# A change to a kernel

A Trainium2 kernel in raw Bass. Each change is traced through the code before it is run; then its result is given, and at the end why.

## The inputs

From the reference program:

~~~python
kernel_name = 'mk_vit_tower_d1_tok_img1024_r4_0c5a11'
~~~

The reference program's inputs, by name, type and shape:

~~~text
x: float32 [16, 3, 96, 96]
L0_tok_weight: float32 [256, 768]
L0_tok_class_token: float32 [1, 1, 256]
L0_tok_pos_embedding: float32 [1, 1, 256]
L0_attn_Wqkv: float32 [256, 768]
L0_attn_Wout: float32 [256, 256]
L0_attn_bout: float32 [256]
L0_ffn_w_q: float32 [256, 512]
L0_ffn_w_k: float32 [256, 512]
L0_ffn_w_gate: float32 [256, 64]
L0_ffn_value_experts: float32 [8, 8, 256, 64]
L0_ffn_output_experts: float32 [8, 8, 64, 256]
~~~

## The kernel

This version passes the check below. Parts that the changes do not touch are left out, as marked.

~~~python
from contextlib import ExitStack
import numpy as np
import concourse.bass as bass
from concourse import mybir
from concourse.alu_op_type import AluOpType as ALU
ACT = mybir.ActivationFunctionType
AX = mybir.AxisListType.X
F32 = mybir.dt.float32
F32R = mybir.dt.float32r
BF16 = mybir.dt.bfloat16
U8 = mybir.dt.uint8
P = 128
B, CH, IMG, PATCH = 16, 3, 96, 16
# ... lines 14 to 19 stand in the diff
DC = DIN // P
T = B * S
GI = 3
G = -(-B // GI)
R = GI * S
RL = -(-R // 16) * 16
# ... lines 26 to 31 stand in the diff
JP = 4
RT = 2
JS = JP // RT
BI = 4
NB = B // BI
UN = KC * BI
NH2, DH2, NE = 8, 64, 8
C2 = NH2 // 2
QR = DH2 + S
# ... lines 41 to 45 left out
TI = [range(t * P // S, (min((t + 1) * P, T) - 1) // S + 1) for t in range(NT)]
TI_MAX = max(len(i) for i in TI)
# ... lines 48 to 53 left out
for _n, _k in (("ident", 128), ("cos", S), ("sin", S), ("par", 4 + JS), ("keep", S), ("cbias", S),
# ... lines 55 to 58 left out
def shape_constants():
# ... lines 60 to 64 left out
    i = ((r % DH1) // 2).astype(np.float32)
    theta = np.power(np.float32(10000.0), np.float32(-2.0) * (i - np.float32(1.0)) / np.float32(DH1))
# ... lines 67 to 69 left out
    scale2 = DH2 ** -0.5
    put("par", np.stack([(r // DH1) % 2 == 0, (r // DH1) % 2 == 1, (r < DH2) * scale2, (r >= DH2) * scale2]
                    + [r // 32 % JS == j for j in range(JS)], 1))
    k2 = np.arange(S)
    key = r % DH2
    put("keep", ((key < S)[:, None] & (key[:, None] <= k2[None, :])).astype(np.float32))
    put("cbias", np.where((k2[None, :] > (r % DH2)[:, None]) & (r % DH2 < S)[:, None], -BIG, 0.0).astype(np.float32))
    put("blk2", ((key < S)[:, None] & ((r // DH2)[:, None] == np.arange(32)[None, :] // DH1)).astype(np.float32))
# ... lines 78 to 92 left out
def vit_block(nc, x, tokw, vecs, consts, wqkv, wout, w2, ve, oe, mask_rows, out):
    with ExitStack() as ctx:
        def sem(name):
            return ctx.enter_context(nc.semaphore(name))
        def sbuf(stack, name, shape, dt=F32, side="left"):
            return stack.enter_context(nc.sbuf_tensor(name, shape, dt, side=side))
        cst = sbuf(ctx, "cst", [P, NCONST])
        ident_bf = sbuf(ctx, "ident_bf", [P, P], BF16)
        gate_sel = sbuf(ctx, "gate_sel", [NH2 * NE, NH2, DH2], F32R)
        ones = sbuf(ctx, "ones", [P, P])
        half_neg = sbuf(ctx, "half_neg", [P, GI])
        h = sbuf(ctx, "h", [R, G, D])
        W2C = 2 * NH2 * DH2 + NH2 * NE
        w2s = ExitStack()
        w2hi = sbuf(w2s, "w2hi", [P, KC, W2C], F32R, "right")
        w2lo = sbuf(w2s, "w2lo", [P, KC, W2C], F32R, "right")
        NVR = 2
        veraw = sbuf(ctx, "veraw", [P, NVR, KC, NH2 * DH2])
        vehi = sbuf(ctx, "vehi", [P, NVR, KC, NH2 * DH2], F32R)
        velo = sbuf(ctx, "velo", [P, NVR, KC, NH2 * DH2], F32R)
        stat6 = sbuf(ctx, "stat6", [R, 2, 6])
        mv = sbuf(ctx, "mv", [R, 2, G, 2])
        lnv = sbuf(ctx, "lnv", [R, 2, G])
        rstd = sbuf(ctx, "rstd", [R, 2, G])
        xhat = sbuf(ctx, "xhat", [R, 2, D])
        first = ExitStack()
# ... lines 119 to 130 stand in the diff
        NQB = 3
        qb = sbuf(tok, "qb", [R, NQB, DIN], BF16)
        NQT = 4
        qT = sbuf(tok, "qT", [P, NQT, DC, R + 1], BF16)
# ... lines 135 to 137 left out
        wqraw = sbuf(tok, "wqraw", [P, NW, KC, D])
# ... lines 139 to 141 left out
        msq = sbuf(tok, "msq", [R, G])
        rrms = sbuf(tok, "rrms", [R, G])
        amc = sbuf(tok, "amc", [R, G])
        iam = sbuf(tok, "iam", [R, G])
# ... lines 146 to 167 stand in the diff
        x2hi = sbuf(ctx, "x2hi", [P, KC, TP], F32R)
        x2lo = sbuf(ctx, "x2lo", [P, KC, TP], F32R)
        h1T = sbuf(last, "h1T", [P, KC, TP])
        ez = sbuf(last, "ez", [P, NT, NH2 * NE])
# ... lines 172 to 181 left out
        sc = sbuf(last, "sc", [QR, 2, C2 * GI, S])
        pe2 = sbuf(last, "pe2", [QR, 2, C2 * GI, S])
        mx2 = sbuf(last, "mx2", [QR, 2, C2 * GI])
        sm2 = sbuf(last, "sm2", [QR, 2, C2 * GI])
        rs2 = sbuf(last, "rs2", [QR, 2, C2 * GI])
        prob = sbuf(last, "prob", [QR, C2, T])
        ptb = sbuf(last, "ptb", [P, NT, NH2, TI_MAX, S])
        yo = sbuf(last, "yo", [P, KC, 2, HALF])
        qk = ExitStack()
        q2 = sbuf(qk, "q2", [P, C2, T])
        k2 = sbuf(qk, "k2", [P, C2, T])
        qk.close()
        NOR, NOE = 4, 2
        def oe_units(name, n, dt):
            return [sbuf(last, f"{name}{u}", [P, OEU, D], dt) for u in n]
        late = range(NOE, NOR)
        oeraw, oehi, oelo = oe_units("oeraw", [1], F32), oe_units("oehi", late, F32R), oe_units("oelo", late, F32R)
# ... lines 199 to 203 left out
        w2s.close()
        NGR = 3
        ot = sbuf(last, "ot", [P, T], F32, "right")
        oT = sbuf(last, "oT", [P, 2, 2, T], F32R, "right")
        gx = sbuf(last, "gx", [P, NGR, 2, 2, HALF], F32R, "right")
        ps = ctx.enter_context(nc.psum_tensor("ps", [P, 8, 512], F32))
# ... lines 210 to 212 left out
        ve_in = [sem(f"ve_in{e}") for e in range(NVR)]
        oe_in = [sem(f"oe_in{e}") for e in range(NOR)]
        mask_out = sem("mask_out")
        mask_in = [sem(f"mask_in{w}") for w in range(NMR)]
# ... lines 217 to 223 stand in the diff
            v2_ready oT_hi oThi_ready oTlo_ready g_ready main_ps oehi_ready oelo_ready acc_done out_ready qchain lnchain""".split()
        sm = {n: sem(n) for n in names}
        def cols(name, rows=P):
            a, b = _C[name]
            return cst[0:rows, a:b]
        def images(g):
            return min(GI, B - g * GI)
        def split3(pe, o, lhi, llo, rhi, rlo, start, stop):
            pe.matmul(o, llo, rhi, start=start, stop=False)
            pe.matmul(o, lhi, rlo, start=False, stop=False)
            return pe.matmul(o, lhi, rhi, start=False, stop=stop)
        NVI = 4
        NV = B // NVI
        def qk_set(hf, c):
            return [("qk", hf, c, kind) for kind in range(2)]
# ... lines 239 to 247 stand in the diff
            return RSTEPS * (len([j for j in PJ[:n] if j[0] == "qk"]) // 2) + 2
        QK2 = [(hf, c, kind) for hf in range(2) for c in range(C2) for kind in "kq"]
        PV_AT = 1
        PVB = [4 + 2 * ((c - 1) % 2) for c in range(C2)]
        NOP = (NB - 1) * BI * S // R
# ... lines 253 to 268 left out
        TILE_G = [TI[t][-1] // GI for t in range(NT)]
# ... lines 270 to 275 left out
        START = [("turn", 0), ("turn", 1), ("total", 0), ("bias", 0), ("turn", 2), ("embed", 0), ("turn", 3), ("embed", 1),
                 ("turn", 4), ("embed", 2), ("turn", 5), ("x", 0), ("embed", 3), ("x", 1), ("embed", 4), ("x", 2),
                 ("embed", 5), ("x", 3), ("job", 0), ("x", 4), ("job", 1), ("x", 5), ("job", 2), ("job", 3)]
        NSTART = len([w for w in START if w[0] == "job"])
        block = ctx.enter_context(nc.Block())
        @block.sync
        def _(sp):
# ... lines 283 to 295 left out
            sp.dma_start(w2raw[:], w2).then_inc(w2_in, 16)
# ... lines 297 to 309 left out
            def mask_load(w):
# ... lines 311 to 313 left out
                for p_ in range(2):
                    r0 = (2 * c + p_) * NE + e
                    sp.dma_start(maskb[p_ * DH2:(p_ + 1) * DH2, w % NMR],
                                 bcast(mask_rows[r0:r0 + MEU], 0, DH2)).then_inc(mask_in[w % NMR], 16)
# ... lines 318 to 339 left out
                for hf in range(2):
                    sp.wait_ge(sm["out_ready"], 2 * m + hf + 1)
                    sp.dma_start(out[m, :, hf], yo[:, m, hf]).then_inc(out_done, 16)
# ... lines 343 to 353 stand in the diff
                                   ALU.subtract).then_inc(sm["wqlo_ready"], 1)
            for g in range(G):
                pool.wait_ge(sm["sq_done"], g + 1)
                s_ = slice(g, g + 1)
# ... lines 358 to 363 stand in the diff
                pool.wait_ge(sm["w2hi_ready"], n + 1)
                part = slice(n % 2 * W2C // 2, (n % 2 + 1) * W2C // 2)
                pool.tensor_tensor(w2lo[:, n // 2, part], w2raw[:, n // 2, part], w2hi[:, n // 2, part].bitcast(F32),
                                   ALU.subtract).then_inc(sm["w2lo_ready"], 1)
# ... lines 368 to 373 left out
            for g in range(G - 1):
                if g < NW:
                    pool.wait_ge(sm["xhat_ready"], g + 1)
# ... lines 377 to 386 stand in the diff
            pool.wait_ge(sm["en_ready"], 2 * 2)
            w2_lo(0)
            pool.wait_ge(sm["en_ready"], 2 * 3)
# ... lines 390 to 393 left out
            def ve_lo(e):
# ... lines 395 to 397 left out
                pool.tensor_tensor(velo[:, e % NVR], veraw[:, e % NVR], vehi[:, e % NVR].bitcast(F32),
                                   ALU.subtract).then_inc(sm["velo_ready"], 1)
            for g in range(GI):
                rstd_of(1, g)
            pool.wait_ge(sm["x2lo_ready"], GI)
            ve_lo(0)
            for g in range(GI, G):
# ... lines 405 to 407 left out
            def less_max(g):
                k, n = g % 2, C2 * images(g)
                pool.wait_ge(sm["sc_ready"], g + 1)
                pool.tensor_tensor(sc[:, k, 0:n], sc[:, k, 0:n], bcast(mx2[:, k, 0:n], 2, S),
                                   ALU.subtract).then_inc(sm["sub_ready"], 1)
            def probabilities(g):
                k, ni = g % 2, images(g)
                n = C2 * ni
                pool.wait_ge(sm["rs_ready"], g + 1)
                pool.tensor_tensor(prob[:, :, g * R:g * R + ni * S].rearrange("p c (i s) -> p c i s", s=S),
                                   pe2[:, k, 0:n].rearrange("p (c i) s -> p c i s", c=C2),
                                   bcast(rs2[:, k, 0:n].rearrange("p (c i) -> p c i", c=C2), 3, S),
                                   ALU.mult).then_inc(sm["p2_ready"], 1)
            def oe_lo(u):
                pool.wait_ge(sm["oehi_ready"], u + 1)
                pool.tensor_tensor(oelo[u % NOR][:], oeraw[RAW[u]][:], oehi[u % NOR][:].bitcast(F32),
                                   ALU.subtract).then_inc(sm["oelo_ready"], 1)
            for n in range(NJ):
# ... lines 426 to 433 left out
                if n >= LAST:
                    e, t, h0, h1 = JOBS[n]
                    m, hs = TROWS[t], slice(h0, h1)
                    pool.wait_ge(sm["sel_ready"], n - NT + 1)
                    pool.tensor_tensor(v2[0:m, t, hs], v2[0:m, t, hs], bcast(gtop[0:m, t, hs], 2, DH2),
                                       ALU.mult).then_inc(sm["v2_ready"], 1)
        @block.scalar
        def _(act):
# ... lines 442 to 447 left out
            def round_up(g):
                act.wait_ge(sm["qpar"], g + 1)
                act.activation(xp[0:R, g], xp[0:R, g], ACT.Copy, bias=ROUND,
                               scale=qsc[:, g:g + 1]).then_inc(sm["yround_ready"], 1)
            def quantised_T(g):
                act.wait_ge(sm["qT_ps"], g + 1)
                if g >= NQT:
                    act.wait_ge(sm["proj_ps"], g - NQT + 1)
                src = ps[:, g % 2, :].bitcast(BF16)[:, 0:DC * (R + 1)].rearrange("p (c t) -> p c t", c=DC)
# ... lines 457 to 464 stand in the diff
                act.activation(wqhi[:, b], wqraw[:, b], ACT.Copy).then_inc(sm["wqhi_ready"], 1)
            def w2_hi(n):
                part = slice(n % 2 * W2C // 2, (n % 2 + 1) * W2C // 2)
                act.wait_ge(w2_in, 16)
                act.activation(w2hi[:, n // 2, part], w2raw[:, n // 2, part], ACT.Copy).then_inc(sm["w2hi_ready"], 1)
            def proj_read(n):
                what, a, c, kind = PJ[n]
                act.wait_ge(sm["proj1_ps"], n + 1)
                if what == "qk":
# ... lines 474 to 480 stand in the diff
                else:
                    if a == 0:
                        act.wait_ge(sm["vblk_zero"], 1)
                    for ii in range(2):
                        src = ps[DH2 * ii:DH2 * ii + S, PJB[n], :].rearrange("p (i a x) -> p i a x", a=2, x=P)
                        for p_ in range(2):
                            dst = vblk[DH2 * p_:DH2 * p_ + S, NVI * a + ii:NVI * (a + 1):2, :, p_]
                            ins = act.activation(dst, src[:, :, p_].rearrange("p i (h d) -> p i h d", d=DH1), ACT.Copy)
                ins.then_inc(sm["act_read"], 1)
            def bias_rows():
                act.wait_ge(sm["bias_ps"], 1)
                act.activation(biasb[:], ps[0:R, 7, :].rearrange("p (a d) -> p a d", a=2),
                               ACT.Copy).then_inc(sm["bias_sb"], 1)
# ... lines 494 to 503 left out
            act.activation(tern[:], tw[:], ACT.Copy, bias=-ROUND).then_inc(sm["tern_ready"], 1)
# ... lines 505 to 515 left out
            quantised_T(5)
            x1_hi(0)
            wq_hi(2)
            x1_hi(1)
# ... lines 520 to 530 stand in the diff
                if kind == 1 and b >= 1:
                    act.wait_ge(sm["den_ps"], b)
                for t in range(2):
                    act.wait_ge(sm["s_ps"], 4 * b + 2 * kind + t + 1)
                    src = ps[0:QR, 2 * t:2 * t + 2, 0:KC * 2 * JS * S]
                    if kind == 0:
                        dst = en[:, b % 2, t].rearrange("p r c i j s -> p r (c i j s)")
                    else:
# ... lines 539 to 561 stand in the diff
                    act.wait_ge(sm["ve_ps"], NT * (e - NVR + 1))
                act.activation(vehi[:, e % NVR], veraw[:, e % NVR], ACT.Copy).then_inc(sm["vehi_ready"], 1)
# ... lines 564 to 570 stand in the diff
            def x2_hi(g):
                act.wait_ge(sm["x2T_ps"], g + 1)
                src = ps[:, 2 + g % 2, 0:2 * KC * R].rearrange("p (a c t) -> p a c t", a=2, c=KC)
                act.activation(h1T[:, :, g * R:(g + 1) * R], src[:, 1], ACT.Copy)
                act.activation(x2hi[:, :, g * R:(g + 1) * R], src[:, 0], ACT.Copy).then_inc(sm["x2hi_ready"], 1)
            def exp_gate(t):
                act.wait_ge(sm["gate_ps"], t + 1)
                act.activation(ez[0:TROWS[t], t], ps[0:TROWS[t], t % 2, 0:NH2 * NE], ACT.Exp,
                               scale=-1.0).then_inc(sm["ez_ready"], 1)
            def qk2_evac(n):
                hf, c, kind = QK2[n]
                act.wait_ge(sm["qk2_ps"], n + 1)
                src, col = ps[:, 4 + n % 4, 0:HALF], slice(hf * HALF, (hf + 1) * HALF)
                if kind == "k":
                    act.activation(k2[:, c, col], src, ACT.Copy).then_inc(sm["qk2_ready"], 1)
                else:
                    act.activation(q2[:, c, col], src, ACT.Copy, scale=DH2 ** -0.5).then_inc(sm["qk2_ready"], 1)
            for kind, n in D_ORDER:
                if kind == "turn":
                    x2_hi(n)
                elif kind == "gate":
                    exp_gate(n)
                elif kind == "qk":
                    qk2_evac(n)
            def first_expert(g):
                act.wait_ge(sm["ve_ps"], g + 1)
                act.activation(v2[0:TROWS[g], g].rearrange("p a b -> p (a b)"), ps[0:TROWS[g], 4 + g % 4, :],
                               ACT.Copy).then_inc(sm["sel0_ready"], 1)
            def exp2(g):
# ... lines 600 to 602 left out
                n = C2 * images(g)
                act.activation(pe2[:, g % 2, 0:n], sc[:, g % 2, 0:n], ACT.Exp).then_inc(sm["e2_ready"], 1)
            def gmT_evac(g):
                act.wait_ge(sm["gmT_ps"], g + 1)
                act.activation(gmThi[:, g * P:g * P + TROWS[g]], ps[0:NH2 * NE, g % 2, 0:TROWS[g]],
                               ACT.Copy).then_inc(sm["gmThi_ready"], 1)
            def spread_p(t):
                m = TROWS[t]
                act.wait_ge(sm["pt_ps"], t + 1)
                src = ps[0:m, t % 2, :].rearrange("p (h s) -> p h s", h=NH2)[:, :, 0:S]
                for j in range(len(TI[t])):
                    ins = act.activation(ptb[0:m, t, :, j], src, ACT.Copy,
                                         scale=cols("blk", m)[:, t * TI_MAX + j:t * TI_MAX + j + 1])
                ins.then_inc(sm["ptb_ready"], 1)
            def oe_hi(u):
# ... lines 618 to 620 left out
                act.activation(oehi[u % NOR][:], oeraw[RAW[u]][:], ACT.Copy).then_inc(sm["oehi_ready"], 1)
# ... lines 622 to 625 left out
            for n in range(2 * C2):
                c, hf = n // 2, n % 2
                act.wait_ge(sm["gateb_ps"], n + 1)
                act.activation(gateb[:, c, hf * HALF:(hf + 1) * HALF], ps[:, hf, 0:HALF],
                               ACT.Copy).then_inc(sm["gateb_ready"], 1)
# ... lines 631 to 639 left out
            def oT_hi(c):
# ... lines 641 to 643 left out
                act.activation(oT[:, c % 2, 0], ot[:], ACT.Copy).then_inc(sm["oThi_ready"], 1)
# ... lines 645 to 649 left out
        def _(dve):
# ... lines 651 to 659 left out
            def quant_scales(groups):
                def each(op):
                    for g in groups:
                        op(slice(g, g + 1)).then_inc(sm["qchain"], 1)
# ... lines 664 to 667 left out
                each(lambda s_: dve.tensor_scalar(amc[:, s_], amax[:, s_], rrms[:, s_], Q_EPS, ALU.mult, ALU.max))
                each(lambda s_: dve.reciprocal(iam[:, s_], amc[:, s_]))
                for g in groups:
                    s_ = slice(g, g + 1)
                    dve.scalar_tensor_tensor(out=qsc[:, s_], in0=rrms[:, s_], scalar=127.0, in1=iam[:, s_],
                                             op0=ALU.mult, op1=ALU.mult).then_inc(sm["qpar"], 1)
            def quantised(g):
# ... lines 675 to 677 left out
                dve.tensor_scalar(qb[:, g % NQB], xp[0:R, g], ROUND, 127.0, ALU.subtract,
# ... lines 679 to 684 left out
            def ln_apply(which, g):
# ... lines 686 to 689 left out
                dve.tensor_scalar(xhat[:, g % 2], h[:, g], mv[:, which, g, 0:1], rstd[:, which, g:g + 1],
                                  ALU.subtract, ALU.mult).then_inc(sm["xhat_ready"], 1)
            def embed(g):
# ... lines 693 to 695 left out
                    dve.wait_ge(sm["dqs_ready"], 1)
                step("h0_ready", dve.scalar_tensor_tensor(
                    out=h[:, g], in0=ps[0:R, 2 + g % 2, 0:D], scalar=dqs[:, g:g + 1], in1=biasb[:, 0],
                    op0=ALU.mult, op1=ALU.add))
# ... lines 700 to 708 stand in the diff
            quant_scales([0])
            absmax(1)
            quantised(0)
            quant_scales([1])
# ... lines 713 to 716 left out
            step("wscale", dve.tensor_scalar(small[:, 1:2], ps[:, 6, 0:1], 1.0 / (D * DIN), Q_EPS, ALU.mult, ALU.max))
            step("wscale", dve.reciprocal(small[:, 2:3], small[:, 1:2]))
            step("clip_t", dve.tensor_scalar(tw[:], tw[:], small[:, 2:3], 1.0, ALU.mult, ALU.min))
# ... lines 720 to 725 left out
            step("wscale", dve.tensor_scalar(small[:, 3:4], small[:, 1:2], 1.0 / 127.0, None, ALU.mult))
# ... lines 727 to 729 left out
            dve.tensor_scalar(dqs[:], amc[:], small[0:R, 3:4], None, ALU.mult).then_inc(sm["dqs_ready"], 1)
# ... lines 731 to 749 left out
            x1_lo(4)
            x1_lo(5)
            def rope(r):
# ... lines 753 to 785 stand in the diff
                if b:
                    dve.wait_ge(sm["yT_ready"], b)
                dve.wait_ge(sm["den_ps"], b + 1)
                dve.reciprocal(rden[:], ps[:, 5 + 2 * (b % 2), 0:UN * S]).then_inc(sm["rden_ready"], 1)
            def normalise(b):
                dve.wait_ge(sm["rden_ready"], b + 1)
                dve.wait_ge(sm["pv_ps"], b + 1)
                dve.tensor_tensor(yT[:, :, b * BI * S:(b + 1) * BI * S],
                                  ps[:, 4 + 2 * (b % 2), 0:UN * S].rearrange("p (c t) -> p c t", c=KC),
                                  rden[:].rearrange("p (c t) -> p c t", c=KC), ALU.mult).then_inc(sm["yT_ready"], 1)
# ... lines 796 to 808 left out
            def x2_lo(g):
                dve.wait_ge(sm["x2hi_ready"], g + 1)
                tc = slice(g * R, (g + 1) * R)
                dve.tensor_tensor(x2lo[:, :, tc], ps[:, 2 + g % 2, 0:KC * R].rearrange("p (c t) -> p c t", c=KC),
                                  x2hi[:, :, tc].bitcast(F32), ALU.subtract).then_inc(sm["x2lo_ready"], 1)
# ... lines 814 to 833 left out
            def gates(tiles):
                m, n, w = TROWS[tiles[0]], len(tiles), slice(tiles[0], tiles[-1] + 1)
# ... lines 836 to 839 left out
                top, first = gtop[0:m, w].rearrange("p t h -> p (t h)"), grk[0:m, 0:n].rearrange("p t h -> p (t h)")
# ... lines 841 to 844 left out
                step("gchain", dve.tensor_tensor(eq, eq, bcast(cols("rank", m), 1, n * NH2), ALU.mult))
                step("gchain", dve.tensor_reduce(first, eq, AX, ALU.max))
                step("gchain", dve.tensor_tensor(hot, eq, bcast(first, 2, NE), ALU.is_equal))
                dve.tensor_tensor(heads(gm[0:m, w]), hot, gt, ALU.mult).then_inc(sm["gm_ready"], 1)
            def row_max(g):
                k, n = g % 2, C2 * images(g)
# ... lines 851 to 853 left out
                for p_ in range(2):
                    rows = slice(DH2 * p_, DH2 * p_ + S)
                    src = ps[rows, 2 + p_, 0:n * S].rearrange("p (u s) -> p u s", s=S)
                    step("schain", dve.tensor_tensor(sc[rows, k, 0:n], src, bcast(cols("cbias")[rows], 1, n), ALU.add))
                dve.tensor_reduce(mx2[:, k, 0:n], sc[:, k, 0:n], AX, ALU.max).then_inc(sm["sc_ready"], 1)
            def row_sum(g):
                k, n = g % 2, C2 * images(g)
# ... lines 861 to 865 left out
            def gate_halves(t):
                dve.wait_ge(sm["gmThi_ready"], t + 1)
                tc, m = slice(t * P, t * P + TROWS[t]), TROWS[t]
                dve.tensor_tensor(gmTlo[:, tc], ps[0:NH2 * NE, t % 2, 0:m], gmThi[:, tc].bitcast(F32),
                                  ALU.subtract).then_inc(sm["gmTlo_ready"], 1)
                dve.tensor_scalar(maskT[:, tc], gmThi[:, tc].bitcast(F32), 0.0, None,
                                  ALU.is_gt).then_inc(sm["maskT_ready"], 1)
            def select(n):
# ... lines 874 to 880 left out
                dve.copy_predicated(v2[0:m, t, h0:h1], bcast(onehot[0:m, t, h0:h1, e], 2, DH2),
                                    ps[0:m, JBANK[n], 0:(h1 - h0) * DH2].rearrange("p (a b) -> p a b", b=DH2)).then_inc(
                    sm["sel_ready"], 1)
            def first_chunk(hf):
                col = slice(hf * HALF, (hf + 1) * HALF)
# ... lines 886 to 891 left out
                dve.tensor_tensor(gx[:, 0, 0, hf], maskb[:, 0, 0, col], oT[:, 0, 0, col].bitcast(F32),
                                  ALU.mult).then_inc(sm["g_ready"], 1)
                step("oT_hi", dve.tensor_tensor(oT[:, 0, 1, col], ot[:, col], oT[:, 0, 0, col].bitcast(F32), ALU.subtract))
                dve.tensor_tensor(gx[:, 0, 1, hf], maskb[:, 0, 0, col], oT[:, 0, 1, col].bitcast(F32),
                                  ALU.mult).then_inc(sm["glo_ready" if hf else "g0_ready"], 1)
# ... lines 897 to 909 left out
            def oe_lo(u):
# ... lines 911 to 913 left out
                dve.tensor_tensor(oelo[u % NOR][:], oeraw[RAW[u]][:], oehi[u % NOR][:].bitcast(F32),
                                  ALU.subtract).then_inc(sm["oelo_ready"], 1)
            def by_half(a):
                return a.rearrange("p (a t) -> p a t", a=2)
            for k in range(1, C2 * NE):
                c, w = k // NE, k // MEU
                if k % NE == PV_AT + 3 and c + 1 < C2:
                    o = PVB[c + 1]
                    dve.wait_ge(sm["pv2_ps"], c + 1)
                    dve.tensor_tensor(by_half(ot[:]), ps[:, o:o + 2, 0:HALF], by_half(gateb[:, c + 1]),
                                      ALU.mult).then_inc(sm["ot_ready"], 1)
                if k % NE == PV_AT + 5 and c + 1 < C2:
                    dve.wait_ge(sm["oThi_ready"], c + 1)
                    dve.tensor_tensor(oT[:, (c + 1) % 2, 1], ot[:], oT[:, (c + 1) % 2, 0].bitcast(F32),
                                      ALU.subtract).then_inc(sm["oTlo_ready"], 1)
# ... lines 929 to 936 left out
                dve.tensor_tensor(gx[:, k % NGR].rearrange("p a b t -> p a (b t)"),
                                  bcast(maskb[:, w % NMR, k % MEU], 1, 2), oT[:, c % 2].bitcast(F32),
                                  ALU.mult).then_inc(sm["glo_ready"], 1)
            for m in range(KC):
                for hf in range(2):
                    dve.wait_ge(sm["acc_done"], 2 * m + hf + 1)
                    dve.tensor_tensor(yo[:, m, hf], ps[:, 2 * m + hf, 0:HALF], h1T[:, m, hf * HALF:(hf + 1) * HALF],
                                      ALU.add).then_inc(sm["out_ready"], 1)
        @block.tensor
        def _(pe):
            def bias_job():
                pe.wait_ge(const_in, 16)
                pe.wait_ge(vec_in, 16)
                for a in range(2):
                    ins = pe.matmul(ps[0:R, 7, a * D:(a + 1) * D], cols("rowsel", 3)[:, a * R:(a + 1) * R], vrow[:],
                                    start=True, stop=True)
                ins.then_inc(sm["bias_ps"], 1)
            def total_job():
                pe.wait_ge(sm["pool_setup"], 2)
                pe.wait_ge(sm["wabs"], 1)
                pe.matmul(ps[:, 6, 0:1], ones[:], small[:, 0:1], start=True, stop=True).then_inc(sm["tot_ps"], 1)
            def qT_there(g):
                pe.wait_ge(sm["qT2_sb"], g + 1)
# ... lines 960 to 980 left out
            def turn_x(g):
                pe.wait_ge(sm["xhat_ready"], g + 1)
                if g >= 2:
                    pe.wait_ge(sm["x1lo_ready"], g - 1)
# ... lines 985 to 988 left out
            def bank_free(m):
                pe.wait_ge(sm["act_read"], act_reads(m))
                if PJ[m][0] == "qk":
                    pe.wait_ge(sm["rope_t"], rope_reads(m))
            def proj_job(n):
                what, a, c, kind = PJ[n]
                pe.wait_ge(sm["x1lo_ready"], GI if n < NEARLY else G)
                pe.wait_ge(sm["wqlo_ready"], kind + 1 if what == "qk" else NW)
                if PJPREV[n] >= 0:
                    bank_free(PJPREV[n])
                elif PJB[n] >= 6:
                    pe.wait_ge(sm["bias_sb"], 1)
                elif PJB[n] >= 4:
                    pe.wait_ge(sm["x1lo_ready"], G)
                elif PJB[n] >= 2:
                    pe.wait_ge(sm["h0_ready"], G)
                else:
# ... lines 1006 to 1021 stand in the diff
            for what, n in START:
                if what == "turn":
                    turn_q(n)
                elif what == "total":
                    total_job()
                elif what == "bias":
                    bias_job()
                elif what == "embed":
                    embed(n)
                elif what == "x":
# ... lines 1032 to 1049 stand in the diff
                    for ii in range(2):
                        i = b * BI + 2 * t + ii
                        for c in range(KC):
                            o = (c * 2 + ii) * JS * S
                            for r in range(RT):
                                rows = slice(r * P // RT, (r + 1) * P // RT)
                                key = (kun if kind else krot)[rows, c, i]
                                qry = (qun if kind else qrot)[rows, c, i].rearrange("p a b -> p (a b)")
                                ins = pe.matmul(ps[0:QR, 2 * t + r, o:o + JS * S], key, qry, start=True, stop=True)
# ... lines 1059 to 1066 stand in the diff
                    if ii % 2 == 0:
                        pe.wait_ge(sm["en_ready"], 2 * b + ii // 2 + 1)
                    if b == NB - 1 and ii == 2:
                        turn_x2(0)
                    for c in range(KC):
                        u = c * BI + ii
                        for j in range(JP):
                            vv = vblk[:, b * BI + ii, c * JP + j].rearrange("p a b -> p (a b)")
                            ins = pe.matmul(ps[32 * j:32 * j + 32, 4 + 2 * (b % 2), u * S:(u + 1) * S], vv,
                                            en[:, b % 2, ii // 2, j // JS, c, ii % 2, j % JS], start=True, stop=True)
                ins.then_inc(sm["pv_ps"], 1)
# ... lines 1078 to 1085 stand in the diff
                    ins = pe.matmul(ps[32 * j:32 * j + 32, 5 + 2 * (b % 2), 0:UN * S], cols("blk2", QR),
                                    ed[:, j // JS, :, :, j % JS], start=True, stop=True)
                ins.then_inc(sm["den_ps"], 1)
            def out_proj(g):
# ... lines 1090 to 1096 left out
                for k in range(KC):
                    ins = pe.matmul(ps[0:R, o, w:w + D], yT[:, k, g * R:(g + 1) * R], wo[:, k],
                                    start=(k == 0), stop=(k == KC - 1))
                ins.then_inc(sm["op_ps"], 1)
            def turn_x2(g):
# ... lines 1102 to 1106 left out
                for a in range(2):
                    for c in range(KC):
                        src = (h[:, g] if a else xhat[:, g % 2])[:, c * P:(c + 1) * P]
                        o = (a * KC + c) * R
                        ins = pe.transpose(ps[:, 2 + g % 2, o:o + R], src, cst[0:R, 0:R])
# ... lines 1112 to 1118 stand in the diff
                    out_proj(0)
                    out_proj(1)
                    denominators(b)
                    for g in range(2, NOP):
                        out_proj(g)
                attend(b)
            NQ = NH2 * DH2
            def gate_job(t):
                if t == 1:
                    pe.wait_ge(sm["h1_ready"], G)
                elif t >= 2:
                    pe.wait_ge(sm["ez_ready"], t - 1)
                pe.wait_ge(sm["x2lo_ready"], groups_of(t))
                tc = slice(t * P, t * P + TROWS[t])
                for k in range(KC):
                    ins = split3(pe, ps[0:TROWS[t], t % 2, 0:NH2 * NE], x2hi[:, k, tc], x2lo[:, k, tc],
                                 w2hi[:, k, 2 * NQ:], w2lo[:, k, 2 * NQ:], k == 0, k == KC - 1)
                ins.then_inc(sm["gate_ps"], 1)
            def qk2_job(n):
                hf, c, kind = QK2[n]
                if n == 0:
                    pe.wait_ge(sm["h1_ready"], 2)
                elif n == 1:
                    pe.wait_ge(sm["h1_ready"], NOP)
                elif n < 4:
# ... lines 1144 to 1146 left out
                base = (NQ if kind == "k" else 0) + c * P
                tc = slice(hf * HALF, (hf + 1) * HALF)
                pe.wait_ge(sm["x2lo_ready"], 3 if hf == 0 else G)
                for k in range(KC):
                    ins = split3(pe, ps[:, 4 + n % 4, 0:HALF], w2hi[:, k, base:base + P], w2lo[:, k, base:base + P],
                                 x2hi[:, k, tc], x2lo[:, k, tc], k == 0, k == KC - 1)
                ins.then_inc(sm["qk2_ps"], 1)
            pe.wait_ge(sm["w2lo_ready"], 4)
            for kind, n in D_ORDER:
                if kind == "turn":
                    if n:
                        turn_x2(n)
                elif kind == "gate":
                    gate_job(n)
                elif kind == "out":
# ... lines 1162 to 1164 left out
            def value_job(n):
# ... lines 1166 to 1169 left out
                elif before < NT:
# ... lines 1171 to 1175 left out
                tc, f = slice(t * P, t * P + TROWS[t]), slice(h0 * DH2, h1 * DH2)
                for k in range(KC):
                    ins = split3(pe, ps[0:TROWS[t], JBANK[n], 0:(h1 - h0) * DH2], x2hi[:, k, tc], x2lo[:, k, tc],
# ... lines 1179 to 1189 left out
            def gate_rows(n):
                c, hf = n // 2, n % 2
                if n < 2:
                    pe.wait_ge(sm["gmTlo_ready"], NT)
                    pe.wait_ge(sm["pool_setup"], 3)
                else:
                    pe.wait_ge(sm["gateb_ready"], n - 1)
                rows, col = gate_sel[:, 2 * c:2 * c + 2].rearrange("p a b -> p (a b)"), slice(hf * HALF, (hf + 1) * HALF)
                pe.matmul(ps[:, hf, 0:HALF], rows, gmTlo[:, col], start=True, stop=False)
                pe.matmul(ps[:, hf, 0:HALF], rows, gmThi[:, col], start=False, stop=True).then_inc(sm["gateb_ps"], 1)
            def scores2(g):
# ... lines 1201 to 1205 left out
                ni = images(g)
# ... lines 1207 to 1227 left out
            def attend2(c, t, o):
                m, runs = TROWS[t], []
                for i in TI[t]:
                    kind = (i // (B // 2), t > 0 and i in TI[t - 1], t + 1 < NT and i in TI[t + 1])
# ... lines 1232 to 1253 left out
            def product(k, m, hf):
                u = k // OEU
                col = slice(m * P, (m + 1) * P)
                return split3(pe, ps[:, 2 * m + hf, 0:HALF], oehi[u % NOR][:, k % OEU, col], oelo[u % NOR][:, k % OEU, col],
                              gx[:, k % NGR, 0, hf], gx[:, k % NGR, 1, hf], k == 0, k == C2 * NE - 1)
            def first_product(hf):
# ... lines 1260 to 1265 left out
                for m in range(KC):
                    o, col = operands(m)
# ... lines 1268 to 1270 left out
                for m in range(KC):
                    o, col = operands(m)
# ... lines 1273 to 1345 left out
~~~

## The check

Each version is built for the chip and then run in the instruction-level simulator with its race detector on. The run must end, and the outputs must be finite and agree with the reference within bounds. A version can fail by a data race, a semaphore race, a deadlock, NaN or inf, wrong values, a read of memory that it has not written, or a refusal by the build. The simulator fills memory that was never written with NaN and refuses most reads of bytes that still belong to an earlier tile.

## Change 1, to the kernel above

~~~diff
--- before.py
+++ after.py
@@ -14,6 +14,7 @@
 SIDE = IMG // PATCH
 NPATCH = SIDE * SIDE
 S = NPATCH + 1
+SE = S + S % 2
 D = 256
 KC = D // P
 DIN = PATCH * PATCH * CH
@@ -26,6 +27,7 @@
 TP = G * R
 NT = -(-T // P)
 HALF = T // 2
+QH = B // 2 * SE
 NH1, DH1 = 16, 16
 NW = 3
 PAIRS = NH1 // 2
@@ -119,12 +121,14 @@
         proj = ExitStack()
         wqhi = sbuf(proj, "wqhi", [P, NW, KC, D], F32R, "right")
         wqlo = sbuf(proj, "wqlo", [P, NW, KC, D], F32R, "right")
-        x1hi = sbuf(proj, "x1hi", [P, KC, TP], F32R, "right")
-        x1lo = sbuf(proj, "x1lo", [P, KC, TP], F32R, "right")
-        x1hi2 = sbuf(proj, "x1hi2", [P, KC, B, DH2], F32R, "right")
-        x1lo2 = sbuf(proj, "x1lo2", [P, KC, B, DH2], F32R, "right")
+        x1hi = sbuf(proj, "x1hi", [P, KC, B, DH2], F32R, "right")
+        x1lo = sbuf(proj, "x1lo", [P, KC, B, DH2], F32R, "right")
         wo = sbuf(first, "wo", [P, KC, D])
         biasb = sbuf(first, "biasb", [R, 2, D])
+        kun = sbuf(first, "kun", [P, KC, B, QR])
+        krot = sbuf(first, "krot", [P, KC, B, QR])
+        w2raw = sbuf(first, "w2raw", [P, KC, W2C])
+        vblk = sbuf(first, "vblk", [QR, B, PAIRS, 2, DH1])
         tok = ExitStack()
         xp = sbuf(tok, "xp", [RL, G, DIN])
         sqjunk = sbuf(tok, "sqjunk", [R, 2, DIN])
@@ -146,22 +150,16 @@
         qsc = sbuf(tok, "qsc", [R, G])
         dqs = sbuf(tok, "dqs", [R, G])
         tok.close()
-        ropet = sbuf(first, "ropet", [P, 2, 2, HALF])
-        ropex = sbuf(first, "ropex", [P, 2, HALF])
-        partner = sbuf(first, "partner", [P, 2, HALF])
+        ropet = sbuf(first, "ropet", [P, 2, 2, QH])
+        ropex = sbuf(first, "ropex", [P, 2, QH])
+        partner = sbuf(first, "partner", [P, 2, QH])
         qun = sbuf(first, "qun", [P, KC, B, JS, S])
-        kun = sbuf(first, "kun", [P, KC, B, QR])
         qrot = sbuf(first, "qrot", [P, KC, B, JS, S])
-        krot = sbuf(first, "krot", [P, KC, B, QR])
-        vblk = sbuf(first, "vblk", [QR, B, PAIRS, 2, DH1])
-        w2raw = sbuf(first, "w2raw", [P, KC, W2C])
+        rden = sbuf(proj, "rden", [P, UN * S], F32, "right")
+        yT = sbuf(proj, "yT", [P, KC, TP], F32, "right")
+        en = sbuf(proj, "en", [QR, 2, 2, RT, KC, 2, JS, S], F32, "right")
+        ed = sbuf(proj, "ed", [QR, RT, KC, BI, JS, S], F32, "right")
         proj.close()
-        soft = ExitStack()
-        en = sbuf(soft, "en", [QR, 2, 2, RT, KC, 2, JS, S], F32, "right")
-        ed = sbuf(soft, "ed", [QR, RT, KC, BI, JS, S], F32, "right")
-        rden = sbuf(soft, "rden", [P, UN * S], F32, "right")
-        yT = sbuf(soft, "yT", [P, KC, TP], F32, "right")
-        soft.close()
         first.close()
         last = ctx
         v2 = sbuf(last, "v2", [P, NT, NH2, DH2])
@@ -217,7 +215,7 @@
         out_done = sem("out_done")
         names = """pool_setup ident_ready bias_ps bias_sb wabs tot_ps wscale clip_t tern_pre tern_ready sq_done msq_ready rrms_ready
             qpar dqs_ready amaxed yround_ready qb_ready qT_ps proj_ps h0_ready lnv_ready rstd_ready xhat_ready x1T_ps x1hi_ready
-            x1lo_ready x1_apart apart_zero keys_zero vblk_zero wqhi_ready wqlo_ready w2hi_ready w2lo_ready act_read rope_t krot_ready proj1_ps qT2_sb
+            x1lo_ready apart_zero keys_zero vblk_zero wqhi_ready wqlo_ready w2hi_ready w2lo_ready act_read rope_t proj1_ps qT2_sb
             s_ps exp_ready en_ready pv_ps den_ps rden_ready yT_ready yT_pad op_ps h0b_ready h1_ready x2T_ps x2hi_ready
             x2lo_ready qk2_ps qk2_ready gate_ps ez_ready gchain gm_ready gmT_ps gmThi_ready gmTlo_ready maskT_ready gateb_ps gateb_ready
             s2_ps sc_ready sub_ready e2_ready schain sc_zero rs_ready p2_ready pt_ps pv0_ps g0_ready pv2_ps ot_ready glo_ready ptb_ready vehi_ready velo_ready ve_ps sel0_ready sel_ready
@@ -239,9 +237,9 @@
         PJ = qk_set(0, 0) + qk_set(0, 1) + [("v", m, 0, 0) for m in range(NV // 2)] + qk_set(1, 0)
         PJ += [("v", m, 0, 0) for m in range(NV // 2, NV)] + qk_set(1, 1)
         NPJ, NEARLY = len(PJ), KC * 2
-        PJB = [0, 1] + [2, 3] + [4, 5] + [6, 7] + [0, 1] + [4, 5]
+        PJB = [0, 1] + [2, 3] + [4, 5] + [6, 7] + [4, 5] + [6, 7]
         PJPREV = [max([m for m in range(n) if PJB[m] == PJB[n]], default=-1) for n in range(NPJ)]
-        RSTEPS = 6
+        RSTEPS = 8
         def act_reads(n):
             return n + 1
         def rope_reads(n):
@@ -343,11 +341,10 @@
             sp.wait_ge(out_done, 16 * 2 * KC)
         @block.gpsimd
         def _(pool):
-            pool.memset(ones[:], 1.0).then_inc(sm["pool_setup"], 1)
             pool.memset(half_neg[:], -0.5).then_inc(sm["pool_setup"], 1)
-            for apart in (x1hi2, x1lo2):
-                pool.memset(apart[:, :, :, S:].bitcast(F32), 0.0).then_inc(sm["apart_zero"], 1)
-            pool.wait_ge(sm["pool_setup"], 2)
+            pool.memset(vblk[:].rearrange("p i h a b -> p (i h a b)"), 0.0).then_inc(sm["vblk_zero"], 1)
+            pool.memset(kun[:, :, :, S:DH2], 0.0).then_inc(sm["keys_zero"], 1)
+            pool.wait_ge(sm["pool_setup"], 1)
             def qkv_lo(b):
                 pool.wait_ge(sm["wqhi_ready"], b + 1)
                 pool.tensor_tensor(wqlo[:, b], wqraw[:, b], wqhi[:, b].bitcast(F32),
@@ -358,6 +355,12 @@
                 pool.tensor_scalar(msq[:, s_], ssq[:, s_], 1.0 / DIN, 1e-6, ALU.mult, ALU.add).then_inc(sm["msq_ready"], 1)
                 pool.wait_ge(sm["msq_ready"], g + 1)
                 pool.tensor_tensor(rrms[:, s_], msq[:, s_], half_neg[0:R, 0:1], ALU.pow).then_inc(sm["rrms_ready"], 1)
+                if g == 0:
+                    pool.memset(krot[:, :, :, S:DH2], 0.0).then_inc(sm["keys_zero"], 1)
+                    pool.memset(ones[:], 1.0).then_inc(sm["pool_setup"], 1)
+                elif g == 1:
+                    for apart in (x1hi, x1lo):
+                        pool.memset(apart[:, :, :, S:].bitcast(F32), 0.0).then_inc(sm["apart_zero"], 1)
             pool.wait_ge(const_in, 16)
             pool.tensor_copy(gate_sel[:], bcast(cols("hsel", NH2 * NE), 2, DH2)).then_inc(sm["pool_setup"], 1)
             def w2_lo(n):
@@ -377,10 +380,6 @@
                     qkv_lo(g)
                 if g + 2 < G:
                     rstd_of(0, g + 2)
-            pool.wait_ge(sm["wqlo_ready"], NW)
-            pool.memset(vblk[:].rearrange("p i h a b -> p (i h a b)"), 0.0).then_inc(sm["vblk_zero"], 1)
-            for keys in (kun, krot):
-                pool.memset(keys[:, :, :, S:DH2], 0.0).then_inc(sm["keys_zero"], 1)
             pool.wait_ge(sm["x1lo_ready"], G)
             for g in range(G):
                 pool.tensor_tensor(h[:, g], h[:, g], biasb[:, 1], ALU.add).then_inc(sm["h0b_ready"], 1)
@@ -457,8 +456,9 @@
                 act.activation(qT[:, g % NQT, :, 0:R], src[:, :, 0:R], ACT.Copy).then_inc(sm["qT2_sb"], 1)
             def x1_hi(g):
                 act.wait_ge(sm["x1T_ps"], g + 1)
-                act.activation(x1hi[:, :, g * R:(g + 1) * R],
-                               ps[:, 4 + g % 2, 0:KC * R].rearrange("p (c t) -> p c t", c=KC),
+                n = images(g)
+                act.activation(x1hi[:, :, g * GI:g * GI + n, 0:S],
+                               ps[:, 4 + g % 2, 0:KC * R].rearrange("p (c i s) -> p c i s", c=KC, s=S)[:, :, 0:n],
                                ACT.Copy).then_inc(sm["x1hi_ready"], 1)
             def wq_hi(b):
                 act.wait_ge(wqkv_in, 16)
@@ -474,7 +474,7 @@
                     if n == 0:
                         act.wait_ge(sm["qb_ready"], G)
                     im = slice(a * B // 2, (a + 1) * B // 2)
-                    src = ps[:, PJB[n], 0:HALF].rearrange("p (i s) -> p i s", s=S)
+                    src = ps[:, PJB[n], 0:QH].rearrange("p (i s) -> p i s", s=SE)[:, :, 0:S]
                     for j in range(2):
                         dst = kun[:, c, im, DH2 * j:DH2 * j + S] if kind else qun[:, c, im, j]
                         ins = act.activation(dst, src, ACT.Copy, scale=cols("par")[:, (0 if kind else 4) + j:][:, 0:1])
@@ -520,11 +520,6 @@
             for g in range(2, G):
                 x1_hi(g)
                 w2_hi(g - 2)
-            def x1_apart(hf):
-                tc, im = slice(hf * HALF, (hf + 1) * HALF), slice(hf * B // 2, (hf + 1) * B // 2)
-                for once, apart in ((x1hi, x1hi2), (x1lo, x1lo2)):
-                    src = once[:, :, tc].bitcast(F32).rearrange("p c (i s) -> p c i s", s=S)
-                    act.activation(apart[:, :, im, 0:S], src, ACT.Copy).then_inc(sm["x1_apart"], 1)
             def exps(b, kind):
                 if kind == 0 and b >= 2:
                     act.wait_ge(sm["pv_ps"], b - 1)
@@ -539,23 +534,8 @@
                         src = src.rearrange("p r (c x) -> p r c x", c=KC)
                         dst = ed[:, :, :, 2 * t:2 * t + 2].rearrange("p r c i j s -> p r c (i j s)")
                     act.activation(dst, src, ACT.Exp, scale=DH1 ** -0.5).then_inc(sm["exp_ready"], 1)
-            def keys_turned(r):
-                hf, c = r // KC, r % KC
-                act.wait_ge(sm["keys_zero"], 2)
-                act.wait_ge(sm["rope_t"], RSTEPS * r + 4)
-                src = ropet[:, r % 2, 1].rearrange("p (i s) -> p i s", s=S)
-                for j in range(2):
-                    ins = act.activation(krot[:, c, hf * B // 2:(hf + 1) * B // 2, DH2 * j:DH2 * j + S], src, ACT.Copy,
-                                         scale=cols("par")[:, j:j + 1])
-                ins.then_inc(sm["krot_ready"], 1)
-            for n in range(NPJ):
+            for n in range(NPJ - 2):
                 proj_read(n)
-                if n == 2:
-                    x1_apart(0)
-                elif n == 4:
-                    x1_apart(1)
-                elif n in (5, 7, 9):
-                    keys_turned((n - 5) // 2)
             def ve_hi(e):
                 act.wait_ge(ve_in[e % NVR], 16 * (e // NVR + 1))
                 if e >= NVR:
@@ -564,7 +544,8 @@
             for b in range(NB):
                 exps(b, 0)
                 if b == 0:
-                    keys_turned(3)
+                    proj_read(NPJ - 2)
+                    proj_read(NPJ - 1)
                 exps(b, 1)
                 if b < NVR:
                     ve_hi(b)
@@ -700,9 +681,10 @@
                 ln_stats(0, g)
             def x1_lo(g):
                 dve.wait_ge(sm["x1hi_ready"], g + 1)
-                tc = slice(g * R, (g + 1) * R)
-                dve.tensor_tensor(x1lo[:, :, tc], ps[:, 4 + g % 2, 0:KC * R].rearrange("p (c t) -> p c t", c=KC),
-                                  x1hi[:, :, tc].bitcast(F32), ALU.subtract).then_inc(sm["x1lo_ready"], 1)
+                n = images(g)
+                hi, lo = (x[:, :, g * GI:g * GI + n, 0:S] for x in (x1hi, x1lo))
+                dve.tensor_tensor(lo, ps[:, 4 + g % 2, 0:KC * R].rearrange("p (c i s) -> p c i s", c=KC, s=S)[:, :, 0:n],
+                                  hi.bitcast(F32), ALU.subtract).then_inc(sm["x1lo_ready"], 1)
             absmax(0)
             dve.wait_ge(ident_in, 16)
             dve.tensor_copy(ident_bf[:], cols("ident")).then_inc(sm["ident_ready"], 1)
@@ -753,33 +735,36 @@
                 hf, c = r // KC, r % KC
                 im = slice(hf * B // 2, (hf + 1) * B // 2)
                 def by_image(a):
-                    return a.rearrange("p k (i s) -> p k i s", s=S)
+                    return a.rearrange("p k (i s) -> p k i s", s=SE)[:, :, :, 0:S]
                 def many(ins):
                     ins.then_inc(sm["rope_t"], 1)
                     count["rope_t"] = count.get("rope_t", 0) + 1
                 cos, sin = (bcast(bcast(cols(t), 1, B // 2), 1, 2) for t in ("cos", "sin"))
                 n = PJ.index(("qk", hf, c, 0))
-                own = ps[:, PJB[n]:PJB[n] + 2, 0:HALF]
+                own = ps[:, PJB[n]:PJB[n] + 2, 0:QH]
                 tmp, part = by_image(ropet[:, r % 2]), by_image(ropex[:])
                 dve.wait_ge(sm["act_read"], act_reads(n + 1))
-                if r >= 2:
-                    dve.wait_ge(sm["krot_ready"], r - 1)
                 many(dve.stream_shuffle(partner[:], own, [i ^ 1 for i in range(32)]))
                 step("rope_t", dve.tensor_tensor(tmp, by_image(own), cos, ALU.mult))
                 step("rope_t", dve.tensor_tensor(part, by_image(partner[:]), sin, ALU.mult))
                 step("rope_t", dve.tensor_tensor(tmp, tmp, part, ALU.add))
                 for j in range(2):
-                    many(dve.tensor_scalar(qrot[:, c, im, j], ropet[:, r % 2, 0].rearrange("p (i s) -> p i s", s=S),
-                                           cols("par")[:, 4 + j:5 + j], None, ALU.mult))
+                    many(dve.tensor_scalar(qrot[:, c, im, j], tmp[:, 0], cols("par")[:, 4 + j:5 + j], None, ALU.mult))
+                for j in range(2):
+                    many(dve.tensor_scalar(krot[:, c, im, DH2 * j:DH2 * j + S], tmp[:, 1], cols("par")[:, j:j + 1],
+                                           None, ALU.mult))
             def causal(b):
                 for t in range(2):
                     dve.wait_ge(sm["exp_ready"], 4 * b + t + 1)
                     v = en[:, b % 2, t].rearrange("p r c i j s -> p (r c i j) s")
                     dve.tensor_tensor(v, v, bcast(cols("keep", QR), 1, 2 * KC * JP),
                                       ALU.mult).then_inc(sm["en_ready"], 1)
-            for r in range(2 * KC):
-                rope(r)
+            rope(0)
+            dve.wait_ge(sm["keys_zero"], 2)
+            rope(1)
+            rope(2)
             causal(0)
+            rope(3)
             dve.wait_ge(sm["proj1_ps"], NPJ)
             dve.memset(yT[:, :, T:TP], 0.0).then_inc(sm["yT_pad"], 1)
             def denominators(b):
@@ -1006,16 +991,16 @@
                     qT_there(G - 1)
                 if what == "qk":
                     for k in range(KC):
-                        wb, tc, col = kind, slice(a * HALF, (a + 1) * HALF), slice(c * P, (c + 1) * P)
-                        ins = split3(pe, ps[:, PJB[n], 0:HALF], wqhi[:, wb, k, col], wqlo[:, wb, k, col],
-                                     x1hi[:, k, tc], x1lo[:, k, tc], k == 0, k == KC - 1)
+                        wb, im, col = kind, slice(a * B // 2, (a + 1) * B // 2), slice(c * P, (c + 1) * P)
+                        ins = split3(pe, ps[:, PJB[n], 0:QH].rearrange("p (i s) -> p i s", s=SE),
+                                     wqhi[:, wb, k, col], wqlo[:, wb, k, col],
+                                     x1hi[:, k, im, 0:SE], x1lo[:, k, im, 0:SE], k == 0, k == KC - 1)
                 else:
                     pe.wait_ge(sm["apart_zero"], 2)
-                    pe.wait_ge(sm["x1_apart"], 2 * (a * NVI * 2 // B + 1))
                     for ii in range(NVI // 2):
                         i = NVI * a + 2 * ii
                         for k in range(KC):
-                            xh, xl = (x[:, k, i:i + 2].rearrange("p i s -> p (i s)")[:, 0:QR] for x in (x1hi2, x1lo2))
+                            xh, xl = (x[:, k, i:i + 2].rearrange("p i s -> p (i s)")[:, 0:QR] for x in (x1hi, x1lo))
                             ins = split3(pe, ps[0:QR, PJB[n], ii * D:(ii + 1) * D], xh, xl,
                                          wqhi[:, NW - 1, k], wqlo[:, NW - 1, k], k == 0, k == KC - 1)
                 ins.then_inc(sm["proj1_ps"], 1)
@@ -1032,18 +1017,15 @@
                     turn_x(n)
                 else:
                     proj_job(n)
-            for n in range(NSTART, NPJ):
+            for n in range(NSTART, NPJ - 2):
                 proj_job(n)
             def scores(b, kind):
                 late = b * BI * 2 // B + 1
                 pe.wait_ge(sm["keys_zero"], 2)
                 pe.wait_ge(sm["rope_t"], RSTEPS * KC * late)
-                pe.wait_ge(sm["krot_ready"], KC * late)
                 pe.wait_ge(sm["act_read"], act_reads(PJ.index(("qk", late - 1, KC - 1, 1))))
                 if b == kind == 0:
-                    for n in range(NPJ):
-                        if PJB[n] < 4 and n not in PJPREV:
-                            bank_free(n)
+                    bank_free(NEARLY - 1)
                 for t in range(2):
                     if b + kind:
                         pe.wait_ge(sm["exp_ready"], 4 * b + 2 * kind + t - 1)
@@ -1059,8 +1041,7 @@
                     ins.then_inc(sm["s_ps"], 1)
             def attend(b):
                 if b < 2:
-                    pe.wait_ge(sm["act_read"], act_reads(NPJ - 1))
-                    pe.wait_ge(sm["rope_t"], rope_reads(NPJ - 1))
+                    bank_free(NPJ - 3 if b == 0 else NPJ - 1)
                 if b >= 2:
                     pe.wait_ge(sm["yT_ready"], b - 1)
                 for ii in range(BI):
@@ -1078,8 +1059,7 @@
             def denominators(b):
                 pe.wait_ge(sm["exp_ready"], 4 * b + 4)
                 if b < 2:
-                    pe.wait_ge(sm["act_read"], act_reads(NPJ - 1))
-                    pe.wait_ge(sm["rope_t"], rope_reads(NPJ - 1))
+                    bank_free(NPJ - 3 if b == 0 else NPJ - 1)
                 if b >= 2:
                     pe.wait_ge(sm["yT_ready"], b - 1)
                 for j in range(JP):
@@ -1112,7 +1092,10 @@
                 ins.then_inc(sm["x2T_ps"], 1)
             for b in range(NB):
                 scores(b, 0)
-                if b:
+                if b == 0:
+                    proj_job(NPJ - 2)
+                    proj_job(NPJ - 1)
+                else:
                     denominators(b - 1)
                 scores(b, 1)
                 if b == NB - 1:
~~~

### Trace

1. Hunks in order.
 - Constants: SE=38, QH=8*38=304.
 - Allocations: `x1hi`/`x1lo` take the padded shape [P,2,16,64] and `x1hi2`/`x1lo2` go. `kun`, `krot`, `w2raw`, `vblk` move in front of `tok`. `ropet`/`ropex`/`partner` widen to QH. `rden`, `yT`, `en`, `ed` join `proj` instead of reusing its bytes.
 - Semaphores: `x1_apart` and `krot_ready` go.
 - `PJB` tail becomes [4,5,6,7]; RSTEPS 6 to 8.
 - Pool: memsets of `vblk`, `kun`, `krot`, `ones` and the pads move earlier.
 - ACT: `x1_hi` scatters per image, the qk read skips pads, `x1_apart` and `keys_turned` go, and jobs 10 and 11 are read after `exps(0, 0)`.
 - DVE: `x1_lo` per image, rope strides 38, `krot` written in rope, `rope(3)` after `causal(0)`.
 - PE: qk jobs stream 8x38 columns, the last two jobs follow `scores(0, 0)`, and bank waits change.

2. Shapes. S=37, R=111, G=6, QR=101. `x1_hi(0)` writes images 0..2 from a [P,2,3,37] view; g=3 writes 9..11. At g=5 `images(5)`=1, so image 15 only. `x1_lo` uses the same view with one PSUM input. The qk output is 304 fp32 columns, 1216 bytes, inside one bank; moving operand and output are both [P,8,38]. `partner` [P,2,304] matches `own`. `tmp[:, 1]` is [P,8,37], as is `krot[:, c, im, 64j:64j+37]`. Shapes agree.

3. Are the pad columns defined where read? The qk matmul reads `x1hi[:, k, im, 0:SE]`, whose column 37 comes only from Pool's memset of `[:, :, :, S:]`, and a qk job has no wait on `apart_zero`. It does wait `wqlo_ready >= kind + 1`. `qkv_lo(0)` is issued on Pool after the g loop, hence after the g==1 memsets. The Trainium skill (GPSIMD Engine Reference) says each core starts instruction N+1 as soon as it finishes its share of N and that an instruction completes when all eight cores are done. So the increment from `qkv_lo(0)` follows both memsets. The ordering is indirect, but it holds.

4. Are columns 0:37 ready? Jobs 0..3 wait `x1lo_ready` 3: groups 0..2 give images 0..8, and half 0 needs 0..7. From job 4 on the wait is 6. V jobs take 101 contiguous columns: image i with its 64, then 37 of image i+1; they also wait `apart_zero` 2. `x1_lo` itself waits `x1hi_ready`, so the high half is covered. The removed `x1_apart` guarded only the copies that are gone.

5. Does `stream_shuffle` read unwritten PSUM? It takes all 304 columns of both banks, and PE writes all 304, pads included. In `ropet` and `ropex` column 37 of each image is never written; every reader goes through `by_image(...)[:, :, :, 0:S]`. No unwritten read.

6. `rope_t`: shuffle 1, three steps, two `qrot`, two `krot`, total 8 = RSTEPS. The PSUM reads are the first two, matching the `+ 2` in `rope_reads`. The body of `step` is left out; `many` adds to its `count`, so it evidently waits on the running total. `ropet[r%2]` readers from rope r-2 are DVE instructions counted before the steps of rope r-1, so `krot_ready` has no remaining reader to protect.

7. Banks by job n: 0..7 then 4,5,6,7.
 - Job 8 (bank 4): `bank_free(4)` is `act_read` 5. Job 9: 6.
 - Job 10 (bank 6): `act_read` 7 and `rope_t` 8*2+2=18, when `rope(2)` has read banks 6 and 7. Job 11: 8 and 18.
 - `scores(0, 0)` (banks 0..3): `rope_t` 16 and `act_read` 4, so ropes 0 and 1 and reads 0..3 are done.
 - `attend(0)` (bank 4) and `denominators(0)` (bank 5): `bank_free(9)`, `act_read` 10, covering v reads 8 and 9.
 - `attend(1)` (bank 6) and `denominators(1)` (bank 7): `act_read` 12 and `rope_t` 8*3+2=26, when `rope(3)` has read both.
 No bank is taken while read.

8. Is there a cycle? PE: jobs 0..9, scores(0,0), jobs 10 and 11, scores(0,1), attend(0). ACT: reads 0..9, exps(0,0), reads 10 and 11, exps(0,1). DVE: ropes 0..2, causal(0), rope(3). scores(0,0) needs ropes 0 and 1; exps(0,0) needs `s_ps` 1 and 2; causal(0) needs `exp_ready` 1 and 2; job 10 needs two steps of rope(2), ahead of causal; rope(3) needs `act_read` 12, given before exps(0,1). `proj1_ps` NPJ on DVE comes after that. At b=2, `rope_t` 32 is the full total. No cycle.

9. `pool_setup`: `half_neg` gives 1, `ones` 2 after the first `rrms_ready`, `gate_sel` 3. `total_job` waits 2. Could `gate_sel` meet it in place of `ones`? Per-core order on Pool (step 3) makes `ones` complete first. `ones` needs only `sq_done` 1, and PE's earlier `turn` 0 needs group 0's scale anyway, so nothing loops. `keys_zero` reaches 2 early. Does `rope(0)` write `krot` before that wait? It touches 0:37 and 64:101; the memset touches 37:64. Disjoint. `scores` waits `keys_zero` 2 before reading all 101.

10. Early Pool writes: do `kun`, `krot`, `vblk` share bytes with `tok`? They are allocated before `tok` and outlive it, so they do not. `qun` (9472 bytes) still lies on `tok` bytes; `proj_read(0)` waits `qb_ready` G. `qrot` reaches into `sqjunk` and `qb`; rope waits `act_read`, fed by PE jobs behind turn 5. V reads wait `vblk_zero`.

11. Space. Right side: w2 17408, wq 12288, x1 16384, then 1184+5328+9472+4736 = 66800 bytes, but the last four come after `tok.close()`. In the `tok` phase the right side holds 46080. The full left sum cannot be formed, since NCONST and some `tok` tensors are left out; the printed parts of either phase leave clear room.

12. Later reuse. `v2` lies on `wo`, `biasb` and part of `kun`; `x2hi`, `x2lo` and `h1T` lie on `kun`/`krot`. `x2_hi(0)` waits `x2T_ps`, from `turn_x2(0)` inside `attend(3)`, behind every score matmul on PE, and the Trainium skill (TensorE page) says matmuls complete in program order. `v2` follows `ve_ps`, after the output projection. `w2raw`'s readers finish before PE passes `w2lo_ready` 4. Whether `q2`/`k2` now reach the lower-lying `yT` or `en` depends on left-out sizes and D_ORDER; this stays open.

13. New operands: `krot` by DVE `tensor_scalar` is SBUF to SBUF with a [P,1] fp32 scalar. Pads are zeroed through `.bitcast(F32)`, giving finite zeros. The v jobs see the same zeros between images as before.

14. Weighing: the riskiest new access is column 37 in the qk matmul, closed by `pe.wait_ge(sm["wqlo_ready"], ...)` through Pool's order. Counts, banks and queue order all close. The residual risk is late byte reuse in unseen lines. The forecast is a pass.

Verdict before the run: it passes the check (chance of passing: 79 in 100).

### Result

The version passed the check. It also gave the right result on a Trainium2 chip.

## Why change 1 passed

A near version read memory that it had not written, or went out of bounds:

~~~text
RuntimeError: Attempt to read data for sbuf tensor wqhi (id: 22) accessed memory that's potentially conflicting with
  - en (line 100, 
~~~

From that version to this one:

~~~diff
--- before.py
+++ after.py
@@ -156,11 +156,9 @@
         qun = sbuf(first, "qun", [P, KC, B, JS, S])
         qrot = sbuf(first, "qrot", [P, KC, B, JS, S])
+        rden = sbuf(proj, "rden", [P, UN * S], F32, "right")
+        yT = sbuf(proj, "yT", [P, KC, TP], F32, "right")
+        en = sbuf(proj, "en", [QR, 2, 2, RT, KC, 2, JS, S], F32, "right")
+        ed = sbuf(proj, "ed", [QR, RT, KC, BI, JS, S], F32, "right")
         proj.close()
-        soft = ExitStack()
-        en = sbuf(soft, "en", [QR, 2, 2, RT, KC, 2, JS, S], F32, "right")
-        ed = sbuf(soft, "ed", [QR, RT, KC, BI, JS, S], F32, "right")
-        rden = sbuf(soft, "rden", [P, UN * S], F32, "right")
-        yT = sbuf(soft, "yT", [P, KC, TP], F32, "right")
-        soft.close()
         first.close()
         last = ctx
~~~

The fragile place is the moved pair of projection jobs. PE issues `proj_job(NPJ - 2)` and `proj_job(NPJ - 1)` after `scores(0, 0)`, and both still read `wqhi`, `wqlo`, `x1hi` and `x1lo`. ACT's `exps(0, 0)` writes `en` once `s_ps` reaches 1 and 2, which happens before either job. No wait makes that write follow the jobs, so the bytes must be disjoint. Allocating `en` and `ed` on `proj` before `proj.close()` does this: they lie beside the operands.

In the near version `proj.close()` came first, and `en` was the first tensor on `soft`. By the printed shapes its 9472 bytes cover all 6144 bytes of `wqhi` and 3328 bytes of `wqlo`. The message names exactly that pair: a read of `wqhi` conflicts with `en`. The likely readers are the two moved jobs; the message names no instruction.

In the kernel before the change the same reuse was safe. Every projection job stood ahead of `scores` on PE, and matmuls complete in program order (the Trainium skill, TensorE page), so the first `s_ps` came after all reads of `wqhi`. The deciding rule, shown by the code and the message, is that storage must not be reused while a later reader remains. The final version also gave the right result on the chip.

The trace in hindsight. Step 1 is wrong on one point: the memsets of `ones` and of the pads move later on Pool, from its start into the `g == 0` and `g == 1` passes, while those of `vblk`, `kun` and `krot` do move earlier. The forecast was right, but the decisive hazard was never tested. Step 1 notes that the four tensors join `proj` "instead of reusing its bytes"; step 11 then only adds their space, and step 14 names column 37 as the riskiest access. Steps 7 and 8 closed the banks and the cycle for the moved jobs, without asking whether `exps(0, 0)` could overwrite their operands. The recounts hold: 46080 and 66800 bytes, and `rope_t` waits of 18 and 26. Step 6 guessed at the body of `step`, and step 12 left the late reuse open on unseen lines; the pass settles the latter for the check.

To carry over. When jobs are moved behind the start of a later phase, list the operands they still read and check that no buffer this phase writes is allocated on those bytes.
